# A change to a kernel

A Trainium2 kernel in raw Bass. Each change is traced through the code before it is run; then its result is given, and at the end why.

## The inputs

From the reference program:

~~~python
kernel_name = 'mk_xattn_seq_d1_seqx_r4_ac4c1b'
_drawn_inputs = setup_inputs
def setup_inputs(seed: int=0):
    np.random.seed(seed)
    _w = jnp.asarray
    def _rec_inputs():
        import jax
        import jax.numpy as jnp
        _rk = jax.random.key(seed)
        x = -0.0002928 + 1 * jax.random.normal(jax.random.fold_in(_rk, 1), (8, 256, 256), jnp.float32)
        _lenS = 256 - jax.random.randint(jax.random.fold_in(_rk, 7), (8,), 0, max(1, 256 // 4) + 1, jnp.int32)
        _lenS2 = 256 - jax.random.randint(jax.random.fold_in(_rk, 8), (8,), 0, max(1, 256 // 4) + 1, jnp.int32)
        _ctx_768P = jax.random.normal(jax.random.fold_in(_rk, 11), (8, 16, 192), jnp.float32)
        _ctx_768c = jax.random.dirichlet(jax.random.fold_in(_rk, 511), 0.3 * jnp.ones((16,), jnp.float32), (8, 256))
        _ctx_768t = jnp.einsum('bsk,bkd->bsd', _ctx_768c, _ctx_768P)
        _ctx_768t = _ctx_768t * jax.lax.rsqrt(jnp.mean(jnp.square(_ctx_768t)) + 1e-12) * 0.953939
        ctx_768 = 2.09791e-05 + 1.00001 * (_ctx_768t + 0.3 * jax.random.normal(jax.random.fold_in(_rk, 611), (8, 256, 192), jnp.float32))
        return (x, ctx_768)
    x, ctx_768 = _rec_inputs()
    def _L0_xattn_setup():
        import jax, jax.numpy as jnp
        import numpy as np
        D_Q, D_CTX, N_HEADS, HEAD_DIM = (256, 192, 16, 64)
        INNER = N_HEADS * HEAD_DIM
        EPS = 1e-05
        def _layernorm(x, gamma, beta):
            mu = jnp.mean(x, axis=-1, keepdims=True)
            var = jnp.var(x, axis=-1, keepdims=True)
            return (x - mu) * jax.lax.rsqrt(var + EPS) * gamma + beta
        key = jax.random.key(seed)
        ks = jax.random.split(key, 8)
        B, NQ, NC = (4, 256, 256)
        s_q = 1.0 / np.sqrt(D_Q)
        s_c = 1.0 / np.sqrt(D_CTX)
        s_i = 1.0 / np.sqrt(INNER)
        return {'x': jax.random.normal(ks[0], (B, NQ, D_Q), jnp.float32), 'context': jax.random.normal(ks[1], (B, NC, D_CTX), jnp.float32), 'Wq': jax.random.normal(ks[2], (D_Q, INNER), jnp.float32) * s_q, 'Wk': jax.random.normal(ks[3], (D_CTX, INNER), jnp.float32) * s_c, 'Wv': jax.random.normal(ks[4], (D_CTX, INNER), jnp.float32) * s_c, 'Wo': jax.random.normal(ks[5], (INNER, D_Q), jnp.float32) * s_i, 'bo': jnp.zeros((D_Q,), jnp.float32), 'gamma': jnp.ones((D_Q,), jnp.float32), 'beta': jnp.zeros((D_Q,), jnp.float32)}
    _L0_xattn_all = _L0_xattn_setup()
    _L0_xattn_in = {k: v for k, v in _L0_xattn_all.items() if k in ('Wq', 'Wk', 'Wv', 'Wo', 'bo', 'gamma', 'beta')}
    del _L0_xattn_all
    return {'x': x, 'ctx_768': ctx_768, 'L0_xattn_Wq': _L0_xattn_in['Wq'], 'L0_xattn_Wk': _L0_xattn_in['Wk'], 'L0_xattn_Wv': _L0_xattn_in['Wv'], 'L0_xattn_Wo': _L0_xattn_in['Wo'], 'L0_xattn_bo': _L0_xattn_in['bo'], 'L0_xattn_gamma': _L0_xattn_in['gamma'], 'L0_xattn_beta': _L0_xattn_in['beta']}
def setup_inputs(seed=0):
    import zlib
    import numpy as np
    out = dict(_drawn_inputs(seed))
    spreads = {'L0_xattn_bo': (0.0, 0.1), 'L0_xattn_gamma': (1.0, 0.2), 'L0_xattn_beta': (0.0, 0.309)}
    factors = {}
    for name, (base, spread) in spreads.items():
        noise = np.random.default_rng([zlib.crc32(name.encode()), seed]).standard_normal(out[name].shape)
        drawn = base * np.exp(spread * noise) if base else spread * noise
        out[name] = jnp.asarray(drawn.astype(out[name].dtype))
    for name, factor in factors.items():
        out[name] = (out[name] * factor).astype(out[name].dtype)
    return out
~~~

## The kernel

This version passes the check below. Parts that the changes do not touch are left out, as marked.

~~~python
import concourse.bass as bass
from concourse import mybir
from contextlib import ExitStack
import itertools
def cross_attention_block(nc, x, ctx_in, w_q, w_k, w_v, w_o, b_o, gamma, beta, out):
    fp32 = mybir.dt.float32
    fp32r = mybir.dt.float32r
    ALU = mybir.AluOpType
    ACT = mybir.ActivationFunctionType
    AX = mybir.AxisListType.X
    P = 128
    SEQS, ROWS, D = x.shape
    D_CTX = ctx_in.shape[2]
    INNER = w_q.shape[1]
    HEAD = 64
    HALF = P // 2
    PAIRS = INNER // P
    RT = ROWS // P
    DT = D // P
    EPS = 1e-5
    SCALE = HEAD ** -0.5
    GROUP = 4
    BATCH = 2
    HEADS = 2 * BATCH
    PER_SEQ = PAIRS // BATCH
    STEPS = SEQS * PER_SEQ
    LAST = STEPS + 2
    CT = 3
    CREST = D_CTX - P
# ... lines 30 to 33 left out
    QUART, PIECE = INNER // 4, INNER // 2
    QK_TILES = (K0, K0 + 1, Q0, Q0 + 1)
    def quarter(n):
        return [(i, n * QUART, (n + 1) * QUART) for i in QK_TILES]
    PIECES = quarter(0) + quarter(1) + [(i, 0, PIECE) for i in (V0, V0 + 1)]
# ... lines 39 to 41 left out
    FOR_K = {0: 2, 2: 6, 4: 12, 6: 17}
    FOR_Q = {0: 4, 2: 8, 4: 14, 6: 19}
    FOR_V = {0: 10, 1: 22}
    FOR_O = {0: 15, 1: 20, 2: 23, 3: 24}
    LO_VECTOR = (0, 4, 5, 9, 13, 19, 20, 21)
    LO_POOL = (1, 2, 3, 6, 7, 8, 10, 11, 12, 14, 15, 16, 17, 18, 22, 23)
    WARM = 6
    X_BUFS = 3
    SHIFT = 16
    V_HALF = GROUP * P // 2
    with ExitStack() as ctx:
        def sb(name, shape, dt=fp32):
            return ctx.enter_context(nc.sbuf_tensor(name, shape, dt))
        def bank(name):
            return ctx.enter_context(nc.psum_tensor(name, [P, 512], fp32))
        def sem(name):
            return ctx.enter_context(nc.semaphore(name))
# ... lines 59 to 66 left out
        ident = sb("ident", [P, P])
# ... lines 68 to 85 left out
        x_norm = sb("x_norm", [P, RT, D])
        x_bias = sb("x_bias", [P, 2, RT, D])
        h_full = sb("h_full", [P, DT, ROWS])
        prob = sb("prob", [P, HEADS, RT, ROWS])
# ... lines 90 to 97 left out
        rstd = sb("rstd", [P, RT])
        neg_max = sb("neg_max", [P, HEADS, RT])
        sums = sb("sums", [P, HEADS, RT])
        inv = sb("inv", [P, HEADS, RT])
        ring = [(bank(f"ring{2 * k}_ps"), bank(f"ring{2 * k + 1}_ps")) for k in range(3)]
        mix_ps = bank("mix_ps")
        o_ps = bank("o_ps")
        def qk_banks(u):
            return ring[u % 3 if u else 2]
        def score_bank(u, e):
            return ring[(u - e // 2) % 3][e % 2]
        def context_bank(b):
            return {0: ring[1][0], 1: o_ps}.get(b, mix_ps)
        x_banks = ring[0]
        def part(high, i, c0, c1):
            if i < V0:
                return (w_lo, w_hi)[high][:, i, c0:c1]
            if i < O0:
                return (wv_lo, wv_hi)[high][:, i - V0, c0:c1]
            return (wo_lo, wo_hi)[high][:, i - O0, c0:c1]
        def turned_half(e):
            pair = prob_t[:, e // 2 * 2:e // 2 * 2 + 2, :, :]
            return pair.rearrange("p h j (r x i) -> p (h j r) x i", x=2, i=HALF)[:, :, e % 2, :]
        w_in = [sem(f"w_in{i}") for i in range(len(PIECES))]
        x_loaded = [sem(f"x_loaded{k}") for k in range(X_BUFS)]
        c_loaded = [sem("c_loaded0"), sem("c_loaded1")]
        small_in = sem("small_in")
        bo_in = sem("bo_in")
        ident_zero = sem("ident_zero")
        consts_ready = sem("consts_ready")
        w_hi_ready = sem("w_hi_ready")
        w_lo_ready = sem("w_lo_ready")
        w_lo_pool_ready = sem("w_lo_pool_ready")
        stats_done = sem("stats_done")
        aggr_done = sem("aggr_done")
        var_ready = sem("var_ready")
        rstd_ready = sem("rstd_ready")
        x_norm_first = sem("x_norm_first")
        x_norm_ready = sem("x_norm_ready")
        x_bias_ready = sem("x_bias_ready")
        x_turned = sem("x_turned")
        c_turned = sem("c_turned")
        h_full_ready = sem("h_full_ready")
        h_hi_first = sem("h_hi_first")
        h_second = sem("h_second")
        h_hi_ready = sem("h_hi_ready")
        h_lo_ready = sem("h_lo_ready")
        c_hi_ready = sem("c_hi_ready")
        c_lo_ready = sem("c_lo_ready")
        c_rest_ready = sem("c_rest_ready")
        c_val_ready = sem("c_val_ready")
        projected = sem("projected")
        qk_hi_ready = sem("qk_hi_ready")
        qk_lo_ready = sem("qk_lo_ready")
        v_made = sem("v_made")
        v_ready = sem("v_ready")
        scores_made = sem("scores_made")
        max_ready = sem("max_ready")
        prob_ready = sem("prob_ready")
        inv_ready = sem("inv_ready")
        scaled_pool = sem("scaled_pool")
        scaled_vector = sem("scaled_vector")
        turned = sem("turned")
        prob_t_ready = [sem("prob_t_ready_even"), sem("prob_t_ready_odd")]
        mixed = sem("mixed")
        mix_hi_ready = sem("mix_hi_ready")
        mix_lo_ready = sem("mix_lo_ready")
        o_added = sem("o_added")
        y_part = sem("y_part")
        y_ready = sem("y_ready")
        y_free = [sem("y_free0"), sem("y_free1")]
        block = ctx.enter_context(nc.Block())
        def of_seq(u, offset, first=0):
            b, rest = divmod(u - offset, PER_SEQ)
            return b if rest == 0 and first <= b < SEQS else None
        def before(n, pieces):
            return sum(1 for piece in pieces if piece < n)
        def high_ready(engine, n):
            engine.wait_ge(w_hi_ready, n)
        def low_ready(engine, n):
            engine.wait_ge(w_lo_ready, before(n, LO_VECTOR))
            engine.wait_ge(w_lo_pool_ready, before(n, LO_POOL))
        LOAD, STATS, TURN_C, TURN_X, SPLIT_H, PUT = -5, -5, -4, -3, -2, PER_SEQ + 1
        @block.sync
        def _(sp):
            def load_weight(n):
                i, c0, c1 = PIECES[n]
                dst = w_raw[:, i, c0:c1]
                if i in (Q0, Q0 + 1):
                    sp.dma_start(dst, w_q[(i - Q0) * P:(i - Q0 + 1) * P, c0:c1])\
                        .then_inc(w_in[n], 16)
                elif i < O0:
                    w = w_k if i < Q0 else w_v
                    if i in (K0, V0):
                        sp.dma_start(dst, w[0:P, c0:c1]).then_inc(w_in[n], 16)
                    else:
                        for half in range(2):
                            sp.dma_start(w_raw[half * HALF:(half + 1) * HALF, i, c0:c1],
                                         w[P:D_CTX, c0:c1]).then_inc(w_in[n], 16)
                else:
                    first = ((i - O0) * GROUP + c0 // D) * P
                    rows = w_o[first:first + (c1 - c0) // D * P, :]
                    sp.dma_start(dst.rearrange("p (g n) -> p g n", n=D),
                                 rows.rearrange("(g p) n -> p g n", p=P)).then_inc(w_in[n], 16)
            def load_x(b):
                sp.dma_start(x_in[:, b % X_BUFS, :, :], x_v[b]).then_inc(x_loaded[b % X_BUFS], 16)
            def load_c(b):
                sp.dma_start(c_in[:, b % 2, :, :], c_v[b]).then_inc(c_loaded[b % 2], 16)
            load_x(0)
            for n in range(0, 10):
                load_weight(n)
            load_x(1)
            load_c(1)
            for n in range(10, len(PIECES)):
                load_weight(n)
            sp.dma_start(bo_b[:, :], b_o.partition_broadcast(P)).then_inc(bo_in, 16)
            def step(u):
                b = of_seq(u, LOAD, 2)
                if b is not None:
                    if b >= X_BUFS:
                        sp.wait_ge(x_norm_ready, b - X_BUFS + 1)
                        sp.wait_ge(x_bias_ready, b - X_BUFS + 1)
                    load_x(b)
                    sp.wait_ge(c_turned, b - 1)
                    load_c(b)
                b = of_seq(u, PUT)
                if u == LAST - 1:
                    sp.wait_ge(y_ready, SEQS)
                    sp.dma_start(y_v[SEQS - 1, :, 0, :], y_sb[:, b % 2, 0, :])\
                        .then_inc(y_free[b % 2], 16)
                elif b is not None:
                    sp.wait_ge(y_ready, b + 1)
                    sp.dma_start(y_v[b], y_sb[:, b % 2, :, :]).then_inc(y_free[b % 2], 16)
            for u in range(-1, LAST):
                step(u)
            sp.wait_ge(y_free[0], 16 * (SEQS // 2 + 1))
            sp.wait_ge(y_free[1], 16 * (SEQS // 2 + 2))
        @block.gpsimd
        def _(pool):
            pool.dma_start(gamma_c[:, :], gamma.rearrange("(t p) -> p t", p=P),
                           allow_slow_non_contiguous=True).then_inc(small_in, 16)
            pool.dma_start(beta_c[:, :], beta.rearrange("(t p) -> p t", p=P),
                           allow_slow_non_contiguous=True).then_inc(small_in, 16)
            nc.gpsimd.memset(ident[:, :], 0.0).then_inc(ident_zero, 1)
            nc.gpsimd.memset(neg_half[:, :], -0.5).then_inc(ident_zero, 1)
            pool.wait_ge(ident_zero, 2)
            nc.gpsimd.affine_select(out=ident[:, :], in_=ident[:, :], compare_op=ALU.not_equal,
                                    fill=1.0, base=0, pattern=[[-1, P]], channel_multiplier=1)\
                .then_inc(consts_ready, 1)
            def weight_lo(n):
                i, c0, c1 = PIECES[n]
                pool.wait_ge(w_hi_ready, n + 1)
                nc.gpsimd.tensor_tensor(part(False, i, c0, c1), w_raw[:, i, c0:c1],
                                        part(True, i, c0, c1).bitcast(fp32), ALU.subtract)\
                    .then_inc(w_lo_pool_ready, 1)
            def deviation(b):
                pool.wait_ge(var_ready, b + 1)
                nc.gpsimd.tensor_tensor(rstd[:, :], var_eps[:, :], neg_half[:, :], ALU.pow)\
                    .then_inc(rstd_ready, 1)
            def norm(b):
                pool.wait_ge(x_turned, b)
                pool.wait_ge(rstd_ready, b + 1)
                for r in range(RT):
                    last = nc.gpsimd.tensor_scalar(x_norm[:, r, :], x_in[:, b % X_BUFS, r, :],
                                                   mean_var[:, r, 0:1], rstd[:, r:r + 1],
                                                   ALU.subtract, ALU.mult)
                last.then_inc(x_norm_ready, 1)
            def context_for_values(b):
                if b >= 3:
                    pool.wait_ge(v_made, PER_SEQ * (b - 1))
                pool.wait_ge(c_lo_ready, b + 1)
                for k in range(CT):
                    last = nc.gpsimd.tensor_copy(c_val[:, b % 2, k, :], c_t[:, b % 2, k, :])
                last.then_inc(c_val_ready, 1)
            def bias(b):
                for r in range(RT):
                    last = nc.gpsimd.tensor_tensor(x_bias[:, b % 2, r, :], x_in[:, b % X_BUFS, r, :],
                                                   bo_b[:, :], ALU.add)
                last.then_inc(x_bias_ready, 1)
            deviation(0)
            for n in (1, 2, 3, 6, 7):
                weight_lo(n)
            weight_lo(8)
            def hidden_lo(b):
                pool.wait_ge(h_hi_ready, DT * b)
                for d in range(DT):
                    nc.gpsimd.tensor_tensor(h_lo[:, b % 2, d, :], h_full[:, d, :],
                                            h_hi[:, b % 2, d, :].bitcast(fp32),
                                            ALU.subtract).then_inc(h_lo_ready, 1)
            def step(u):
                if u == 1:
                    weight_lo(14)
                b = 1 if u == 1 else of_seq(u, TURN_C, 2)
                if b is not None:
                    deviation(b)
                    if b >= 2:
# ... lines 294 to 296 left out
                if 0 <= u < STEPS:
                    for e in range(HEADS - 1):
                        pool.wait_ge(inv_ready, HEADS * u + e + 1)
                        for r in range(RT):
                            last = nc.gpsimd.tensor_scalar(prob[:, e, r, :], prob[:, e, r, :],
# ... lines 302 to 304 left out
                if u == 1:
                    pool.wait_ge(scaled_vector, u + 1)
                for n in {0: (10, 11, 12), 1: (15, 16, 17, 18)}.get(u, ()):
                    weight_lo(n)
# ... lines 309 to 316 left out
                for b in (0, 1) if u == PER_SEQ else (of_seq(u, SPLIT_H, 2),):
                    if b is not None:
                        if b == 0:
                            pool.wait_ge(bo_in, 16)
                        if b >= 2:
                            pool.wait_ge(y_ready, b - 1)
                        pool.wait_ge(x_norm_ready, b + 1)
                        bias(b)
            for u in range(-1, LAST):
                step(u)
        @block.scalar
        def _(act):
            act.dma_start(c_in[:, 0, :, :], c_v[0]).then_inc(c_loaded[0], 16)
            def weight_hi(n):
                i, c0, c1 = PIECES[n]
                act.wait_ge(w_in[n], 32 if i in (K0 + 1, V0 + 1) else 16)
                nc.scalar.activation(part(True, i, c0, c1), w_raw[:, i, c0:c1], ACT.Copy)\
                    .then_inc(w_hi_ready, 1)
            def context_hi(b, ps):
                nc.scalar.activation(c_t[:, b % 2, 0, :], ps[:, 0:ROWS], ACT.Copy)
                nc.scalar.activation(c_t[HALF:P, b % 2, 1, :], ps[HALF:P, ROWS:2 * ROWS], ACT.Copy)\
                    .then_inc(c_hi_ready, 1)
            def context_again(b):
                act.wait_ge(c_hi_ready, b + 1)
                nc.scalar.activation(c_rest[:, b % 2, :], c_t[HALF:P, b % 2, 1, :], ACT.Copy)\
                    .then_inc(c_rest_ready, 1)
            def hidden(b, ps):
                for d in range(DT):
                    last = nc.scalar.activation(h_full[:, d, :], ps[:, d * ROWS:(d + 1) * ROWS],
                                                ACT.Identity, bias=beta_c[:, d:d + 1],
                                                scale=gamma_c[:, d:d + 1])
                    last.then_inc(h_full_ready, 1)
            weight_hi(0)
            act.wait_ge(c_turned, 1)
            context_hi(0, context_bank(0))
            for n in (1, 2, 3):
                weight_hi(n)
            act.wait_ge(small_in, 32)
            act.wait_ge(x_turned, 1)
            nc.scalar.activation(h_hi[:, 0, 0, :], x_banks[0][:, 0:ROWS], ACT.Identity,
                                 bias=beta_c[:, 0:1], scale=gamma_c[:, 0:1])\
# ... lines 358 to 363 left out
            def step(u):
                def values_out(n, ps):
                    act.wait_ge(v_made, n + 1)
                    nc.scalar.activation(v_sb[:, n // RT % 2, n % RT, :], ps[:, :], ACT.Copy)\
                        .then_inc(v_ready, 1)
                if u == 1:
                    weight_hi(14)
                def probabilities(e):
                    if 0 <= u < STEPS:
                        act.wait_ge(max_ready, HEADS * u + e + 1)
                        for r in range(RT):
                            last = nc.scalar.activation(prob[:, e, r, :],
                                                        score_bank(u, e)[:, r * ROWS:(r + 1) * ROWS],
                                                        ACT.Exp, bias=neg_max[:, e, r:r + 1],
                                                        accum_out=sums[:, e, r:r + 1])
                        last.then_inc(prob_ready, 1)
                def keys_hi(a):
                    t = BATCH * u + BATCH + a
                    if t < BATCH * STEPS:
                        act.wait_ge(projected, t + 1)
                        nc.scalar.activation(qk_hi[:, a, :, 0:ROWS],
                                             qk_banks(u + 1)[a][:, :].rearrange("p (a b) -> p a b", b=ROWS),
                                             ACT.Copy)\
                            .then_inc(qk_hi_ready, 1)
                probabilities(0)
                probabilities(1)
                if u == 1:
                    act.wait_ge(c_turned, 2)
                    context_hi(1, context_bank(1))
                if u == 2:
                    weight_hi(19)
                if u == STEPS:
                    for a in range(BATCH):
                        act.wait_ge(mixed, u + a)
                        nc.scalar.activation(mix_hi[:, a, :], (mix_ps, ring[2][0])[a][:, 0:ROWS],
                                             ACT.Copy).then_inc(mix_hi_ready, 1)
                elif 1 <= u < STEPS - 1:
                    act.wait_ge(mixed, u)
                    nc.scalar.activation(mix_hi[:, :, :].rearrange("p a b -> p (a b)"),
                                         mix_ps[:, :], ACT.Copy).then_inc(mix_hi_ready, 1)
                probabilities(2)
                keys_hi(0)
                if u == -1:
                    weight_hi(6)
                    weight_hi(7)
                if u == 2:
                    weight_hi(20)
                    weight_hi(21)
                if u >= 2:
                    keys_hi(1)
                probabilities(3)
                if u < 2:
                    keys_hi(1)
                if u == -1:
                    weight_hi(8)
                    weight_hi(9)
                    context_again(0)
                if u == 0:
                    values_out(0, mix_ps)
                    weight_hi(10)
                    weight_hi(11)
                    values_out(1, o_ps)
                if u == 1:
                    weight_hi(15)
                    weight_hi(16)
                def prepared():
                    b = of_seq(u, TURN_C, 2)
                    if b is not None:
                        act.wait_ge(c_turned, b + 1)
                        context_hi(b, context_bank(b))
                    b = of_seq(u, TURN_X, 1)
                    if b is not None:
                        act.wait_ge(h_lo_ready, DT * b)
                        act.wait_ge(x_turned, b + 1)
                        hidden(b, mix_ps)
                    if u == 2:
                        values_out(2, mix_ps)
                    if 2 <= u < STEPS - 1:
                        act.wait_ge(v_made, u + 2)
                        for k, ps in enumerate(qk_banks(u + 1)):
                            last = nc.scalar.activation(
                                v_sb[:, (u + 1) // RT % 2, (u + 1) % RT,
                                     k * V_HALF:(k + 1) * V_HALF],
                                ps[:, 0:V_HALF], ACT.Copy)
                        last.then_inc(v_ready, 1)
                if u != 1:
                    prepared()
                if 0 <= u < STEPS:
                    if u >= 1:
                        act.wait_ge(mixed, u)
                    for e in range(0, HEADS, 2):
                        act.wait_ge(turned, HEADS * u + e + 1)
                        nc.scalar.activation(turned_half(e), score_bank(u, e)[:, :]
                                             .rearrange("p (k i) -> p k i", i=HALF), ACT.Copy)\
                            .then_inc(prob_t_ready[0], 1)
                if u == 0:
                    weight_hi(12)
                    weight_hi(13)
                if u == 1:
                    prepared()
                    weight_hi(17)
                    weight_hi(18)
                if u == 2:
                    context_again(1)
                    weight_hi(22)
                if u == 3:
                    weight_hi(23)
                b = of_seq(u, TURN_C, 2)
                if b is not None:
                    context_again(b)
            for u in range(-1, LAST):
                step(u)
            act.wait_ge(y_ready, SEQS + 1)
            act.dma_start(y_v[SEQS - 1, :, 1, :], y_sb[:, 1, 1, :]).then_inc(y_free[1], 16)
        @block.vector
        def _(dve):
            for k in range(2):
                nc.vector.memset(y_sb[:, k, :, :], 0.0).then_inc(y_free[k], 16)
            def weight_lo(n):
                i, c0, c1 = PIECES[n]
                dve.wait_ge(w_hi_ready, n + 1)
                nc.vector.tensor_tensor(part(False, i, c0, c1), w_raw[:, i, c0:c1],
                                        part(True, i, c0, c1).bitcast(fp32), ALU.subtract)\
                    .then_inc(w_lo_ready, 1)
            def rows_statistics(b, r):
                k = b % X_BUFS
                dve.wait_ge(x_loaded[k], 16 * (b // X_BUFS + 1))
                nc.vector.bn_stats(bn[:, r, :], x_in[:, k, r, :]).then_inc(stats_done, 1)
            def variance(b):
                dve.wait_ge(stats_done, RT * (b + 1))
                nc.vector.memset(var_eps[:, :], 0.0)
                for r in range(RT):
                    last = nc.vector.bn_aggr(mean_var[:, r, :], bn[:, r, :])
                last.then_inc(aggr_done, 1)
            def deviation_base(b):
                dve.wait_ge(aggr_done, b + 1)
                nc.vector.tensor_scalar(var_eps[:, :], mean_var[:, :, 1], EPS, None, ALU.add)\
                    .then_inc(var_ready, 1)
            def statistics(b):
                for r in range(RT):
                    rows_statistics(b, r)
                variance(b)
                deviation_base(b)
            def norm(b, rows=range(RT)):
                dve.wait_ge(rstd_ready, b + 1)
                for r in rows:
                    last = nc.vector.tensor_scalar(x_norm[:, r, :], x_in[:, b, r, :],
                                                   mean_var[:, r, 0:1], rstd[:, r:r + 1],
                                                   ALU.subtract, ALU.mult)
                    if r == RT - 1:
                        last.then_inc(x_norm_ready, 1)
                    elif b == 0:
                        last.then_inc(x_norm_first, 1)
            def context_lo_wide(b, ps):
                nc.vector.tensor_tensor(c_t[:, b % 2, 2, :], ps[:, 0:ROWS],
                                        c_t[:, b % 2, 0, :].bitcast(fp32), ALU.subtract)
            def context_lo_narrow(b, ps):
                dve.wait_ge(c_hi_ready, b + 1)
                nc.vector.tensor_tensor(c_t[0:HALF, b % 2, 1, :], ps[HALF:P, ROWS:2 * ROWS],
                                        c_t[HALF:P, b % 2, 1, :].bitcast(fp32), ALU.subtract)\
                    .then_inc(c_lo_ready, 1)
            def context_lo(b, ps):
                dve.wait_ge(c_hi_ready, b + 1)
                context_lo_wide(b, ps)
                context_lo_narrow(b, ps)
# ... lines 529 to 534 left out
            dve.wait_ge(small_in, 32)
            dve.wait_ge(x_turned, 1)
            nc.vector.tensor_scalar(h_full[:, 1, :], x_banks[1][:, 0:ROWS], gamma_c[:, 1:2],
                                    beta_c[:, 1:2], ALU.mult, ALU.add).then_inc(h_second, 1)
# ... lines 539 to 544 left out
            nc.vector.tensor_tensor(h_lo[:, 0, 0, :], h_full[:, 0, :],
                                    h_hi[:, 0, 0, :].bitcast(fp32), ALU.subtract)\
                .then_inc(h_lo_ready, DT)
            def step(u):
                if u == STEPS:
# ... lines 550 to 562 left out
                def maximum(e):
                    if 0 <= u < STEPS:
                        dve.wait_ge(scores_made, HEADS * u + e + 1)
                        nc.vector.tensor_reduce(neg_max[:, e, :],
                                                score_bank(u, e)[:, :].rearrange("p (r j) -> p r j", r=RT),
                                                AX, ALU.max, negate=True).then_inc(max_ready, 1)
                def inverse(e):
                    if 0 <= u < STEPS:
                        dve.wait_ge(prob_ready, HEADS * u + e + 1)
                        nc.vector.reciprocal(inv[:, e, :], sums[:, e, :]).then_inc(inv_ready, 1)
                def last_head():
                    inverse(HEADS - 1)
                    if 0 <= u < STEPS:
                        dve.wait_ge(inv_ready, HEADS * u + HEADS)
                        for r in range(RT):
                            last = nc.vector.tensor_scalar(prob[:, HEADS - 1, r, :],
                                                           prob[:, HEADS - 1, r, :],
                                                           inv[:, HEADS - 1, r:r + 1], SCALE,
                                                           ALU.mult, ALU.mult)
                        last.then_inc(scaled_vector, 1)
                def keys_lo(a):
                    t = BATCH * u + BATCH + a
                    if t < BATCH * STEPS:
                        dve.wait_ge(qk_hi_ready, t + 1)
                        nc.vector.tensor_tensor(qk_lo[:, a, :, 0:ROWS],
                                                qk_banks(u + 1)[a][:, :]
                                                .rearrange("p (a b) -> p a b", b=ROWS),
                                                qk_hi[:, a, :, 0:ROWS].bitcast(fp32),
                                                ALU.subtract)\
                            .then_inc(qk_lo_ready, 1)
# ... lines 593 to 626 left out
                elif u == STEPS - 1:
                    dve.wait_ge(mixed, u)
                    nc.vector.tensor_copy(mix_hi[:, :, :].rearrange("p a b -> p (a b)"),
                                          mix_ps[:, :]).then_inc(mix_hi_ready, 1)
                    inverse(2)
                if 1 <= u < STEPS:
# ... lines 633 to 644 left out
                if u == 1:
                    dve.wait_ge(x_turned, 1)
                    norm(1, (0,))
                keys_lo(0)
# ... lines 649 to 669 left out
                if b is not None:
                    for d in range(DT):
                        dve.wait_ge(h_full_ready, DT * b + d)
                        nc.vector.tensor_copy(h_hi[:, b % 2, d, :], h_full[:, d, :])\
                            .then_inc(h_hi_ready, 1)
# ... lines 675 to 677 left out
                if 0 <= u < STEPS:
                    if u >= 1:
                        dve.wait_ge(mixed, u)
                    for e in range(1, HEADS, 2):
                        dve.wait_ge(turned, HEADS * u + e + 1)
                        nc.vector.tensor_copy(turned_half(e), score_bank(u, e)[:, :]
                                              .rearrange("p (k i) -> p k i", i=HALF))\
# ... lines 685 to 690 left out
        def _(pe):
            def context_products(high, low):
                tiles = ((0, 0), (1, 1), (0, 2))
                return [(high, i, k) for i, k in tiles] + [(low, i, k) for i, k in tiles[:2]]
            def keep_warm(times):
                for _ in range(times):
                    nc.tensor.transpose(o_ps[:, 0:P], ident[:, :], ident[:, :])
            def turn_c(b, ps):
                for d, first in enumerate((0, D_CTX - P)):
                    for r in range(RT):
                        last = nc.tensor.transpose(
                            ps[:, d * ROWS + r * P:d * ROWS + (r + 1) * P],
                            c_in[:, b % 2, r, first:first + P], ident[:, :])
                last.then_inc(c_turned, 1)
            def turn_x(banks, apart):
                for d in range(DT):
                    for r in range(RT):
                        last = nc.tensor.transpose(
                            banks[d][:, d * apart + r * P:d * apart + (r + 1) * P],
                            x_norm[:, r, d * P:(d + 1) * P], ident[:, :])
                last.then_inc(x_turned, 1)
            def scores(u):
                if u >= 3:
                    pe.wait_ge(v_ready, u + 1)
                for a in range(BATCH):
# ... lines 716 to 719 left out
                    if u == 0 and a == 1:
                        for k in range(BATCH):
                            keys(BATCH + k, k, parts=(1,))
                    pe.wait_ge(qk_lo_ready, BATCH * u + (a + 1 if u == 0 else BATCH))
                    if u >= 1 and a == 1:
                        for h in range(2):
# ... lines 726 to 737 left out
            def mix(w):
# ... lines 739 to 745 left out
                if b is not None:
                    pe.wait_ge(h_full_ready, DT * b + 1)
                for a in range(BATCH):
                    for h in range(2):
# ... lines 750 to 796 left out
            def queries(t, a):
# ... lines 798 to 805 left out
                elif p == 0:
                    pe.wait_ge(h_lo_ready, DT * b + DT)
                for n, (w, h) in enumerate(((w_hi, h_hi), (w_lo, h_hi), (w_hi, h_lo))):
                    if n == 1 and t in FOR_Q:
                        low_ready(pe, FOR_Q[t])
                    if n == 2 and t == 0:
                        pe.wait_ge(h_lo_ready, DT)
                    for d in range(DT):
                        last = nc.tensor.matmul(ps[:, ROWS:2 * ROWS],
# ... lines 815 to 818 left out
            def output(w):
# ... lines 820 to 827 left out
                if w == STEPS - 2:
                    pe.wait_ge(mix_hi_ready, w + 1)
                    for m, weights in ((mix_hi, (wo_hi, wo_lo)), (mix_lo, (wo_hi,))):
                        if m is mix_lo:
                            pe.wait_ge(mix_lo_ready, w + 1)
                        for a in range(BATCH):
                            o, cols = divmod(BATCH * s + a, GROUP)
                            cols = slice(cols * D, (cols + 1) * D)
                            for r in range(RT):
                                for wt in weights:
                                    last = nc.tensor.matmul(
                                        o_ps[:, r * D:(r + 1) * D], m[:, a, r * P:(r + 1) * P],
                                        wt[:, o, cols], start=False, stop=False,
                                        skip_group_check=True)
                    last.then_inc(o_added, 1)
                    return
                pe.wait_ge(mix_lo_ready, w + 1)
                for a in range(BATCH):
                    o, cols = divmod(BATCH * s + a, GROUP)
                    cols = slice(cols * D, (cols + 1) * D)
                    for r in range(RT):
                        passes = ((mix_hi, wo_hi), (mix_lo, wo_hi), (mix_hi, wo_lo))
                        for n, (m, wt) in enumerate(passes):
                            last = nc.tensor.matmul(
                                o_ps[:, r * D:(r + 1) * D], m[:, a, r * P:(r + 1) * P],
                                wt[:, o, cols], start=s == 0 and a == 0 and n == 0 and r == 0,
                                stop=s == PER_SEQ - 1 and a == BATCH - 1 and n == 2,
                                skip_group_check=True)
                last.then_inc(o_added, 1)
            def last_output():
                for a in range(BATCH):
                    o, cols = divmod(PAIRS - BATCH + a, GROUP)
                    cols = slice(cols * D, (cols + 1) * D)
                    pe.wait_ge(mix_hi_ready, STEPS + a)
                    for r in range(RT):
                        for n, wt in enumerate((wo_hi, wo_lo)):
                            nc.tensor.matmul((ring[2][1], ring[1][0])[r][:, 0:D],
                                             mix_hi[:, a, r * P:(r + 1) * P], wt[:, o, cols],
                                             start=a == 0 and n == 0, stop=False,
                                             skip_group_check=True)
                    pe.wait_ge(mix_lo_ready, STEPS + a)
                    for r in range(RT):
                        last = nc.tensor.matmul((ring[2][1], ring[1][0])[r][:, 0:D],
                                                mix_lo[:, a, r * P:(r + 1) * P], wo_hi[:, o, cols],
                                                start=False, stop=a == BATCH - 1,
                                                skip_group_check=True)
                        if a == BATCH - 1:
                            last.then_inc(o_added, 1)
            def turn(u):
                for a in range(BATCH):
                    pe.wait_ge(scaled_pool, (HEADS - 1) * u + 2 + a)
                    if a == BATCH - 1:
                        pe.wait_ge(scaled_vector, u + 1)
                    for k, (h, j, r) in enumerate(itertools.product(range(2), range(RT), range(RT))):
                        for half in range(2):
                            own = slice(half * HALF, (half + 1) * HALF)
                            last = nc.tensor.transpose(
                                score_bank(u, 2 * a + half)[:, k * HALF:(k + 1) * HALF],
                                prob[own, 2 * a + h, r, j * P:(j + 1) * P], ident[own, own])
                            if k == 2 * RT * RT - 1:
                                last.then_inc(turned, 1)
            def values(n, part=None):
                g, j = divmod(n, RT)
                b, half = divmod(g, 2)
                rows = slice(j * P, (j + 1) * P)
                if j == 0 and g in FOR_V and part != 1:
                    high_ready(pe, FOR_V[g])
                tiles = c_val if b else c_t
                if b:
                    pe.wait_ge(c_val_ready, b)
                passes = context_products(wv_hi, wv_lo)
                first = half * PIECE
                if n <= RT:
                    for m, (w, i, k) in enumerate(passes):
                        if part is not None and part != (w is wv_lo):
                            continue
                        if m == CT and j == 0:
                            low_ready(pe, FOR_V[g])
                        last = nc.tensor.matmul((mix_ps, o_ps, mix_ps)[n][:, :], tiles[:, b % 2, k, rows],
                                                w[:, i, first:first + PIECE],
                                                start=m == 0, stop=m == len(passes) - 1,
                                                skip_group_check=True)
                    if part != 0:
                        last.then_inc(v_made, 1)
                    return
                for a, ps in enumerate(qk_banks(n)):
                    pe.wait_ge(qk_lo_ready, BATCH * n + a + 1)
                    for m, (w, i, k) in enumerate(passes[:-1]):
                        if m == CT and j == 0 and g in FOR_V:
                            low_ready(pe, FOR_V[g])
                        nc.tensor.matmul(ps[:, 0:V_HALF], tiles[:, b % 2, k, rows],
                                         w[:, i, first + a * V_HALF:first + (a + 1) * V_HALF],
                                         start=m == 0, stop=False, skip_group_check=True)
                pe.wait_ge(c_rest_ready, b + 1)
                high = (c_rest[:, b % 2, rows], tiles[HALF:P, b % 2, 1, rows])
                for a, ps in enumerate(qk_banks(n)):
                    own = slice(a * HALF, (a + 1) * HALF)
                    last = nc.tensor.matmul(ps[:, 0:V_HALF], high[a],
                                            wv_lo[own, 1, first + a * V_HALF:first + (a + 1) * V_HALF],
                                            start=False, stop=True, skip_group_check=True)
                last.then_inc(v_made, 1)
# ... lines 929 to 932 left out
            keep_warm(WARM + WARM // 3)
            for r, norm_done in enumerate((x_norm_first, x_norm_ready)):
                pe.wait_ge(norm_done, 1)
                for d in range(DT):
                    last = nc.tensor.transpose(x_banks[d][:, r * P:(r + 1) * P],
                                               x_norm[:, r, d * P:(d + 1) * P], ident[:, :])
            last.then_inc(x_turned, 1)
            for a in range(BATCH):
                keys(a, a)
# ... lines 942 to 945 left out
            def step(u):
                if 0 <= u < STEPS:
                    scores(u)
                if 1 <= u < STEPS - 1:
                    keys_rest(u)
                if 1 <= u <= STEPS:
                    mix(u - 1)
                for a in range(BATCH):
                    t = BATCH * u + BATCH + a
                    if 0 <= u and t < BATCH * STEPS:
                        if u:
                            keys(t, a)
                        queries(t, a)
                if 1 <= u < STEPS:
                    output(u - 1)
                if u == STEPS:
                    last_output()
                if u == 0:
                    for part in range(2):
                        values(0, part)
                        values(1, part)
                if u == 1:
                    turn(u)
                b = of_seq(u, TURN_C, 2)
                if b is not None:
                    pe.wait_ge(c_loaded[b % 2], 16 * (b // 2 + 1))
                    turn_c(b, context_bank(b))
                b = of_seq(u, TURN_X, 1)
                if b is not None:
                    pe.wait_ge(x_norm_ready, b + 1)
                    turn_x((mix_ps, mix_ps), ROWS)
                if u == 2:
                    values(2)
                if 2 <= u < STEPS - 1:
                    values(u + 1)
                if u == 0 or 2 <= u < STEPS:
                    turn(u)
            for u in range(-1, LAST):
                step(u)
_INS = ["x", "ctx_768", "L0_xattn_Wq", "L0_xattn_Wk", "L0_xattn_Wv", "L0_xattn_Wo", "L0_xattn_bo",
        "L0_xattn_gamma", "L0_xattn_beta"]
_OUTS = [((8, 256, 256), "float32")]
def kernel(**inputs):
    import numpy as _np
    import concourse.bacc as _bacc
    from concourse import mybir as _mybir
    from concourse.bass_utils import run_bass_kernel_spmd as _run
    nc = _bacc.Bacc("TRN2", target_bir_lowering=False, num_devices=1)
    arrays, args = {}, []
    for name in _INS:
        a = _np.ascontiguousarray(inputs[name])
        arrays[f"in_{name}_dram"] = a
        args.append(nc.dram_tensor(f"in_{name}_dram", a.shape, _mybir.dt.from_np(a.dtype), kind="ExternalInput").ap())
    for i, (shape, dtype) in enumerate(_OUTS):
        dt = _mybir.dt.from_np(_np.dtype(dtype))
        args.append(nc.dram_tensor(f"out_{i}_dram", shape, dt, kind="ExternalOutput").ap())
    cross_attention_block(nc, *args)
    r = _run(nc, [arrays], core_ids=[0])
    return r.results[0]["out_0_dram"]
~~~

## The check

Each version is built for the chip and then run in the instruction-level simulator with its race detector on. The run must end, and the outputs must be finite and agree with the reference within bounds. A version can fail by a data race, a semaphore race, a deadlock, NaN or inf, wrong values, a read of memory that it has not written, or a refusal by the build. The simulator fills memory that was never written with NaN and refuses most reads of bytes that still belong to an earlier tile.

## Change 1, to the kernel above

~~~diff
--- before.py
+++ after.py
@@ -136,6 +136,7 @@
         x_norm_ready = sem("x_norm_ready")
         x_bias_ready = sem("x_bias_ready")
         x_turned = sem("x_turned")
+        x_turned_half = sem("x_turned_half")
         c_turned = sem("c_turned")
         h_full_ready = sem("h_full_ready")
         h_hi_first = sem("h_hi_first")
@@ -177,6 +178,12 @@
         def low_ready(engine, n):
             engine.wait_ge(w_lo_ready, before(n, LO_VECTOR))
             engine.wait_ge(w_lo_pool_ready, before(n, LO_POOL))
+        def x_inside(u):
+            return of_seq(u, TURN_X, 2)
+        def x_is_turned(engine, b):
+            engine.wait_ge(x_turned, min(b, 1) + 1)
+            if b >= 2:
+                engine.wait_ge(x_turned_half, 2 * (b - 1))
         LOAD, STATS, TURN_C, TURN_X, SPLIT_H, PUT = -5, -5, -4, -3, -2, PER_SEQ + 1
         @block.sync
         def _(sp):
@@ -255,7 +262,7 @@
                 nc.gpsimd.tensor_tensor(rstd[:, :], var_eps[:, :], neg_half[:, :], ALU.pow)\
                     .then_inc(rstd_ready, 1)
             def norm(b):
-                pool.wait_ge(x_turned, b)
+                x_is_turned(pool, b - 1)
                 pool.wait_ge(rstd_ready, b + 1)
                 for r in range(RT):
                     last = nc.gpsimd.tensor_scalar(x_norm[:, r, :], x_in[:, b % X_BUFS, r, :],
@@ -426,16 +433,17 @@
                 if u == 1:
                     weight_hi(15)
                     weight_hi(16)
+                def turned_x_out(b):
+                    act.wait_ge(h_lo_ready, DT * b)
+                    x_is_turned(act, b)
+                    hidden(b, mix_ps)
                 def prepared():
                     b = of_seq(u, TURN_C, 2)
                     if b is not None:
                         act.wait_ge(c_turned, b + 1)
                         context_hi(b, context_bank(b))
-                    b = of_seq(u, TURN_X, 1)
-                    if b is not None:
-                        act.wait_ge(h_lo_ready, DT * b)
-                        act.wait_ge(x_turned, b + 1)
-                        hidden(b, mix_ps)
+                    if u == 1:
+                        turned_x_out(1)
                     if u == 2:
                         values_out(2, mix_ps)
                     if 2 <= u < STEPS - 1:
@@ -452,10 +460,12 @@
                     if u >= 1:
                         act.wait_ge(mixed, u)
                     for e in range(0, HEADS, 2):
-                        act.wait_ge(turned, HEADS * u + e + 1)
+                        act.wait_ge(turned, HEADS * u + e + 1 + (e == 0 and x_inside(u) is not None))
                         nc.scalar.activation(turned_half(e), score_bank(u, e)[:, :]
                                              .rearrange("p (k i) -> p k i", i=HALF), ACT.Copy)\
                             .then_inc(prob_t_ready[0], 1)
+                        if e == 0 and x_inside(u) is not None:
+                            turned_x_out(x_inside(u))
                 if u == 0:
                     weight_hi(12)
                     weight_hi(13)
@@ -874,18 +884,43 @@
                         if a == BATCH - 1:
                             last.then_inc(o_added, 1)
             def turn(u):
+                def of_prob(a, k, half):
+                    h, j, r = k // (RT * RT), k // RT % RT, k % RT
+                    own = slice(half * HALF, (half + 1) * HALF)
+                    last = nc.tensor.transpose(
+                        score_bank(u, 2 * a + half)[:, k * HALF:(k + 1) * HALF],
+                        prob[own, 2 * a + h, r, j * P:(j + 1) * P], ident[own, own])
+                    if k == 2 * RT * RT - 1:
+                        last.then_inc(turned, 1)
+                def of_x(k, half):
+                    d, r = divmod(k, RT)
+                    own = slice(half * HALF, (half + 1) * HALF)
+                    first = d * ROWS + r * P + half * HALF
+                    last = nc.tensor.transpose(mix_ps[:, first:first + HALF],
+                                               x_norm[own, r, d * P:(d + 1) * P], ident[own, own])
+                    if k == DT * RT - 1:
+                        last.then_inc(x_turned_half, 1)
+                b = x_inside(u)
                 for a in range(BATCH):
                     pe.wait_ge(scaled_pool, (HEADS - 1) * u + 2 + a)
                     if a == BATCH - 1:
                         pe.wait_ge(scaled_vector, u + 1)
-                    for k, (h, j, r) in enumerate(itertools.product(range(2), range(RT), range(RT))):
+                    per_bank, of_x_bank = 2 * RT * RT, DT * RT
+                    if a == 0 and b is not None:
+                        pe.wait_ge(x_norm_ready, b + 1)
+                        for k in range(per_bank + of_x_bank):
+                            if k < of_x_bank:
+                                of_x(k, 0)
+                            else:
+                                of_prob(a, k - of_x_bank, 0)
+                            if k < per_bank:
+                                of_prob(a, k, 1)
+                            else:
+                                of_x(k - per_bank, 1)
+                        continue
+                    for k in range(per_bank):
                         for half in range(2):
-                            own = slice(half * HALF, (half + 1) * HALF)
-                            last = nc.tensor.transpose(
-                                score_bank(u, 2 * a + half)[:, k * HALF:(k + 1) * HALF],
-                                prob[own, 2 * a + h, r, j * P:(j + 1) * P], ident[own, own])
-                            if k == 2 * RT * RT - 1:
-                                last.then_inc(turned, 1)
+                            of_prob(a, k, half)
             def values(n, part=None):
                 g, j = divmod(n, RT)
                 b, half = divmod(g, 2)
@@ -970,9 +1005,8 @@
                 if b is not None:
                     pe.wait_ge(c_loaded[b % 2], 16 * (b // 2 + 1))
                     turn_c(b, context_bank(b))
-                b = of_seq(u, TURN_X, 1)
-                if b is not None:
-                    pe.wait_ge(x_norm_ready, b + 1)
+                if u == 1:
+                    pe.wait_ge(x_norm_ready, 2)
                     turn_x((mix_ps, mix_ps), ROWS)
                 if u == 2:
                     values(2)
~~~

### Trace

1. The hunks, in order.
 - A new semaphore `x_turned_half`.
 - New helpers `x_inside(u)` and `x_is_turned(engine, b)`.
 - Pool `norm` waits through `x_is_turned(pool, b - 1)`.
 - Act: `turned_x_out(b)` reads `mix_ps` and writes `h_full`. In `prepared` it stays only for u == 1.
 - Act: the e == 0 wait on `turned` rises by one when `x_inside(u)` holds, and `turned_x_out` follows that copy.
 - PE `turn`: `of_prob` and `of_x`. The x transposes (`x_norm` to `mix_ps`) are interleaved with the a == 0 transposes of `prob`.
 - PE `step`: `turn_x` remains only for u == 1.

2. Constants. PAIRS = 8, PER_SEQ = 4, STEPS = 32, RT = DT = 2, HEADS = 4. With TURN_X = -3, b = (u + 3) / 4, so b = 1 falls at u = 1 and `x_inside` gives b = 2 at u = 5, b = 3 at 9, up to b = 7 at 25. `turn(u)` runs for every such u. TURN_X is assigned after `x_inside` is defined but before any block body calls it.

3. Counts of `x_turned`. The prologue gives 1 and `turn_x` at u = 1 gives 2, then none. For b >= 2, `of_x(3, 0)` and `of_x(3, 1)` each add one to `x_turned_half`, so b = 2 ends at 2 and b = 7 at 12. `2 * (b - 1)` gives 2 and 12, which matches. Could a wait for more than 2 on `x_turned` survive? The printed waits are for 1 (dve), 1 (act prologue) and `min(b, 1) + 1`. Lines 649 to 669 and the other gaps are left out, so nothing is claimed about them.

4. Pool `norm`. For b = 2 at u = 4 it waits `x_turned >= 2`, set at u = 1. For b = 3 at u = 8 it waits `x_turned_half >= 2`, set at u = 5. Overwriting `x_norm` therefore follows both halves of the previous transposes, since the full count includes `of_x(3, 1)`, the last reader.

5. The interleaved loop at u = 5, a = 0: `per_bank` = 8 and `of_x_bank` = 4, so 12 trips.
 - k = 0..3: `of_x(0..3, 0)` and `of_prob(0, 0..3, 1)`.
 - k = 4..7: `of_prob(0, 0..3, 0)` and `of_prob(0, 4..7, 1)`.
 - k = 8..11: `of_prob(0, 4..7, 0)` and `of_x(0..3, 1)`.
 
 Every index appears once per half. In `of_prob`, h = k // 4, j = k // 2 % 2 and r = k % 2 equal the old `itertools.product` order.

6. Does `of_x` place its data correctly? The input is `x_norm[own, r, d*128:...]`, 64 partitions by 128 columns, and its transpose is 128 by 64. The target starts at d*256 + r*128 + half*64, so columns of the two halves tile 0..511 of `mix_ps` without overlap. `hidden` reads `ps[:, d*ROWS:(d+1)*ROWS]`, the old layout. Identity `ident[own, own]` and the fp32 types are the forms used for `prob`, so the operands are legal and start at partition 0 or 64.

7. The `turned` order is now reversed within a = 0. Half 1 ends at k = 7 and makes 4u + 1; half 0 ends at k = 11 and makes 4u + 2. Does act read bank 0 too early? Its wait is `HEADS * u + e + 1 + (...)` = 4u + 2, the half 0 finish. Dve e = 1 waits 4u + 2, above its bank's 4u + 1. The Trainium skill's TensorE page states that MATMULs complete in program order, so the counts mean what they say. For a = 1 the order is old: 4u + 3 and 4u + 4, matched by e = 2 and e = 3.

8. Two row tiles writing one bank: half 0 is row tile 0 and half 1 is row tile 64. The skill's PSUM page warns that different row tiles may not access one bank at the same time. Neighbouring pairs go to: (`mix_ps`, bank 1), (bank 0, bank 1), (bank 0, `mix_ps`). `of_x(3, 0)` and `of_x(0, 1)` are separated by `of_prob(0, 3, 1)`, four pairs and `of_prob(0, 4, 0)`: ten transposes, four of them occupying row tile 64 ahead of `of_x(0, 1)`. With completion in program order, the early write has ended by then. The staggering exists for this purpose, and it closes.

9. `mix_ps` ownership. Its earlier contents come from `mix(4)`. Act reads them under `mixed`, and dve makes the low part. `output(4)` on PE waits `mix_lo_ready >= w + 1` = 5 before `turn(5)`; that part needs `mix_hi` too, so both readers have finished. `values(6)` uses `ring[0]`, as n > RT. After the turn, `mix(5)` has `pe.wait_ge(h_full_ready, DT * b + 1)`. The selection of b there is left out, but the printed count 2b + 1 is the end of `hidden(b)`, given one prologue increment (dve's `DT * b + d` agrees). While act reads `mix_ps`, PE writes only banks of `ring` for a = 1.

10. `has_written`: each transpose overwrites its own 64 columns, and clearing bits leaves the other data intact. The packing is the same kind as in a bank of `prob` transposes. No accumulation is open in `mix_ps` after `mix(4)`.

11. Can the move close a cycle? At u = 5 act goes: `values_out` part, `mixed`, e = 0 copy, `hidden(2)`, e = 2 copy. PE reaches a = 0 after `values(6)` and waits `scaled_pool >= 17`, heads 0 and 1 only. `x_norm_ready >= 3` comes from pool's step 4. PE's a = 1 wait on `scaled_vector` is reached after `x_turned_half` has been met. Dve's `h_hi` copy for b = 2 waits `h_full_ready` at u = 6, after dve's e = 1 and e = 3 copies of u = 5, which PE's turn does not need.

12. The remaining edge: `values(6)` waits `qk_lo_ready` 13 and 14 from dve's `keys_lo(0)` and `keys_lo(1)`, and now precedes `hidden(2)`. The `h_hi` copy for b = 2 comes on dve only at u = 6, so neither `keys_lo` of u = 5 stands behind it. `keys_lo(0)` is printed before it; the place of `keys_lo(1)` is left out (649 to 669 or 675 to 677). The printed lines do not show a cycle, and the verdict does not rest on a guess.

13. `h_full` reuse: `turned_x_out(2)` waits `h_lo_ready >= 4`, the end of pool's use for b = 1, long before. Pool's scalings for heads 0 to 2 precede the gap that holds the `hidden_lo` call, so pool is not held by `h_hi_ready` first. `queries` for sequence 2 start at t = 16, in u = 7, two steps after. Last trip u = 25: same counts, with `x_turned_half` ending at 12.

14. Forecast: counts, banks and layout agree. The riskiest new access is act's read of `mix_ps` in `turned_x_out`, closed by `engine.wait_ge(x_turned_half, 2 * (b - 1))`. The residual risk is a cycle through left-out dve lines. A pass is expected.

Verdict before the run: it passes the check (chance of passing: 83 in 100).

### Result

The version failed with a data race.

~~~text
PsumBankConflict: PSUM bank conflict (core 0): PE WRITE(mix_ps) and the earlier PE WRITE(mix_ps) both use PSUM bank 6, partitions 0-31, and nothing orders them: the earlier instruction is PE instruction #650 and engine PE is only synchronized with PE instructions through #621. PSUM collision: two Tensor Engine matmuls from different row tiles (stationary operands at SBUF partitions 0 and 64, tiling mode 64x128) write the same PSUM bank quadrant (partitions 0-127 and 0-127) without ordering. The PE array runs different row tiles of one tiling mode concurrently; on trn2 this is NRT error 1004 (PSUM_COLLISION) at 4 or more fp32 columns per matmul and silently wrong sums at 1-2 columns.
Prior Instruction I-3547 :  PE Matmult out=[dt.float32@mix_ps_set+384:[[512, 128], [1, 64]]] in=[dt.float32@ident_set:[[128, 64], [1, 64]], dt.float32@x_norm_set+384:[[512, 64], [1, 128]]] start_tensor_calc=True stop_tensor_calc=True is_transpose=True tile_size=(64, 128) tile_position=(0, 0)  update:S[x_turned_half]++1
Current Instruction I-3558 :  PE Matmult out=[dt.float32@mix_ps_set+64:[[512, 128], [1, 64]]] in=[dt.float32@ident_set+8256:[[128, 64], [1, 64]], dt.float32@x_norm_set+32768:[[512, 64], [1, 128]]] start_tensor_calc=True stop_tensor_calc=True is_transpose=True tile_size=(64, 128) tile_position=(64, 0) 
~~~

## Trying a fix

The earlier write, I-3547 at `mix_ps` offset 384 from x_norm partition 0, is `of_x(3, 0)`: d = r = 1 gives 256 + 128. The current write, I-3558 at offset 64 from partition 64, is `of_x(0, 1)`. It is the second half's first transpose. #650 is the earlier write; PE had waited only through #621. The change's interleaved loop puts both row tiles into one bank. Step 8 named this danger but took ten intervening transposes and completion order as a cure; neither is synchronization. PE must wait for the first half's completion. `of_x(3, 0)` already increments `x_turned_half`: 2(b - 2) earlier counts plus one give 2b - 3. Waiting just before `of_x(0, 1)` keeps the staggering. The `prob` halves use separate banks and need no such wait.

~~~diff
--- before.py
+++ after.py
@@ -917,4 +917,6 @@
                                 of_prob(a, k, 1)
                             else:
+                                if k == per_bank:
+                                    pe.wait_ge(x_turned_half, 2 * b - 3)
                                 of_x(k - per_bank, 1)
                         continue
~~~

For b = 2 the wait is for 1, for b = 7 it is for 11; each count is supplied by an already issued `of_x(3, 0)`, so PE cannot block itself. The second increment follows the wait, and act and Pool still wait for the full even count. All first-half writes precede the counted one. Remaining risk lies in left-out waits on `x_turned` above 2 and in left-out Vector ordering; a pass is likely. Chance of passing: 86 in 100.

The patched version passed the check.

The run confirms that the named conflict is gone and that no other fault follows; it was not run on a chip. The wait cures the fault with an order that the two halves need. The interleaving stays; the second half of x and what follows on PE can no longer start before `of_x(3, 0)` completes. The `prob` halves write separate banks, so `turn` shows no second place to mend.

## Why change 1 failed

The deciding rule is on the PSUM page of the Trainium skill: different row tiles may not access one bank at the same time, and software must synchronize them. Before the change, `score_bank(u, 2 * a + half)` gave each half its own bank, and `turn_x` read all 128 rows of `x_norm`.

On a chip a true overlap gives error 1004 or wrong sums. Whether the writes would meet across ten transposes is not run and unclear.

The trace in hindsight. Step 8 went wrong. It cited the row-tile warning, then wrote "With completion in program order, the early write has ended by then" and "The staggering exists for this purpose, and it closes." Completion order does not say that one matmul ends before a later one starts: the skill's TensorE page has different row tiles running concurrently, with starts about 4 ns apart.

Step 8 also miscounted: five of the ten transposes are on row tile 64, `of_prob(0, 3, 1)` to `of_prob(0, 7, 1)`, not four. The likeness that step 10 draws to a bank of `prob` transposes holds for the bits only: such a bank takes one half and so one row tile, while `mix_ps` takes both. Step 14 then named act's read as the riskiest access; the riskiest was the second half's PE write. The cycle considered in step 12 did not occur in the patched version's run.

To carry over. carried over: When matmuls or transposes of one tiling mode from different row tiles, such as the two partition halves here, write the same quadrant of one PSUM bank, look for a semaphore wait or an explicit drain between the last write of one row tile and the first of the other; other matmuls between them, and in-order completion, do not supply that order.
